# Two-layer recurrent pipeline: first layer's lead counted in steps (six) instead of groups, PE preparation work rescheduled, and the LSTM bias split moved to four partitions with on-chip DMA placement

A Trainium2 kernel in raw Bass, reviewed for correctness before it was run.

## The reference

~~~python
import numpy as np
import jax
import jax.numpy as jnp
def _softmax(x, axis=-1):
    return jax.nn.softmax(x, axis=axis)
def _gelu(x):
    return jax.nn.gelu(x, approximate=True)
def _silu(x):
    return jax.nn.silu(x)
def _sigmoid(x):
    return jax.nn.sigmoid(x)
def _layernorm(x, axis=-1, eps=1e-05):
    m = jnp.mean(x, axis=axis, keepdims=True)
    v = jnp.var(x, axis=axis, keepdims=True)
    return (x - m) / jnp.sqrt(v + eps)
def _scatter_add(tgt, idx, src, axis=0):
    return tgt.at[idx].add(src)
def _segment_sum(src, seg, n):
    return jax.ops.segment_sum(src, seg, n)
kernel_name = 'mk_cond_resid_d2_seqx_r4_ab7e6a'
def setup_inputs(seed: int=0):
    np.random.seed(seed)
    _w = jnp.asarray
    def _rec_inputs():
        import jax
        import jax.numpy as jnp
        _rk = jax.random.key(seed)
        x = -0.000125 + 0.9999 * jax.random.normal(jax.random.fold_in(_rk, 1), (8, 256, 256), jnp.float32)
        _lenS = 256 - jax.random.randint(jax.random.fold_in(_rk, 7), (8,), 0, max(1, 256 // 4) + 1, jnp.int32)
        _lenS2 = 256 - jax.random.randint(jax.random.fold_in(_rk, 8), (8,), 0, max(1, 256 // 4) + 1, jnp.int32)
        cond_1024 = -0.00493535 + 1.00056 * jax.random.normal(jax.random.fold_in(_rk, 11), (8, 256), jnp.float32)
        return (x, cond_1024)
    x, cond_1024 = _rec_inputs()
    def _L0_cond_setup():
        import jax, jax.numpy as jnp
        import numpy as np
        N, T, D, H = (64, 128, 256, 256)
        key = jax.random.key(seed)
        k1, k2, k3, k4 = jax.random.split(key, 4)
        x = jax.random.normal(k1, (N, T, D), dtype=jnp.float32)
        h0 = jax.random.normal(k2, (N, H), dtype=jnp.float32)
        Wx = jax.random.normal(k3, (D, H), dtype=jnp.float32) / np.sqrt(D)
        Wh = jax.random.normal(k4, (H, H), dtype=jnp.float32) / np.sqrt(H)
        b = jnp.zeros((H,), dtype=jnp.float32)
        return {'x': x, 'h0': h0, 'Wx': Wx, 'Wh': Wh, 'b': b}
    _L0_cond_all = _L0_cond_setup()
    _L0_cond_in = {k: v for k, v in _L0_cond_all.items() if k in ('Wx', 'Wh', 'b')}
    del _L0_cond_all
    def _L1_cond_setup():
        import jax, jax.numpy as jnp
        import numpy as np
        import math
        D = 256
        H = 256
        key = jax.random.key(seed)
        k1, k2, k3, k4 = jax.random.split(key, 4)
        x = jax.random.normal(k1, (64, 128, D), dtype=jnp.float32)
        h0 = jax.random.normal(k2, (64, H), dtype=jnp.float32)
        Wx = jax.random.normal(k3, (D, 4 * H), dtype=jnp.float32) / math.sqrt(D)
        Wh = jax.random.normal(k4, (H, 4 * H), dtype=jnp.float32) / math.sqrt(H)
        b = jnp.zeros((4 * H,), dtype=jnp.float32)
        return {'x': x, 'h0': h0, 'Wx': Wx, 'Wh': Wh, 'b': b}
    _L1_cond_all = _L1_cond_setup()
    _L1_cond_in = {k: v for k, v in _L1_cond_all.items() if k in ('Wx', 'Wh', 'b')}
    del _L1_cond_all
    return {'x': x, 'cond_1024': cond_1024, 'L0_cond_Wx': _L0_cond_in['Wx'], 'L0_cond_Wh': _L0_cond_in['Wh'], 'L0_cond_b': _L0_cond_in['b'], 'L1_cond_Wx': _L1_cond_in['Wx'], 'L1_cond_Wh': _L1_cond_in['Wh'], 'L1_cond_b': _L1_cond_in['b']}
def reference(x, cond_1024, L0_cond_Wx, L0_cond_Wh, L0_cond_b, L1_cond_Wx, L1_cond_Wh, L1_cond_b):
    import jax
    import jax.numpy as jnp
    def _L0_cond_ref(x, h0, Wx, Wh, b):
        import jax, jax.numpy as jnp
        import numpy as np
        N, T, D, H = (64, 128, 256, 256)
        xW = jnp.einsum('ntd,dh->nth', x, Wx) + b
        xW_t = jnp.swapaxes(xW, 0, 1)
        def step(prev_h, xw):
            next_h = jnp.tanh(prev_h @ Wh + xw)
            return (next_h, next_h)
        _, h_t = jax.lax.scan(step, h0, xW_t)
        return jnp.swapaxes(h_t, 0, 1)
    def _L1_cond_ref(x, h0, Wx, Wh, b):
        import jax, jax.numpy as jnp
        import numpy as np
        import math
        D = 256
        H = 256
        xz = jnp.einsum('ntd,dk->ntk', x, Wx) + b
        c0 = jnp.zeros_like(h0)
        def step(carry, xz_t):
            prev_h, prev_c = carry
            z = xz_t + prev_h @ Wh
            ai, af, ao, ag = jnp.split(z, 4, axis=1)
            i = jax.nn.sigmoid(ai)
            f = jax.nn.sigmoid(af)
            o = jax.nn.sigmoid(ao)
            g = jnp.tanh(ag)
            next_c = f * prev_c + i * g
            next_h = o * jnp.tanh(next_c)
            return ((next_h, next_c), next_h)
        _, hs = jax.lax.scan(step, (h0, c0), jnp.swapaxes(xz, 0, 1))
        return jnp.swapaxes(hs, 0, 1)
    x = x + _L0_cond_ref(x, cond_1024, L0_cond_Wx, L0_cond_Wh, L0_cond_b)
    x = x + _L1_cond_ref(x, cond_1024, L1_cond_Wx, L1_cond_Wh, L1_cond_b)
    return x
_drawn_inputs = setup_inputs
def setup_inputs(seed=0):
    import zlib
    import numpy as np
    out = dict(_drawn_inputs(seed))
    spreads = {'L0_cond_b': (0.0, 0.1), 'L1_cond_b': (0.0, 0.285)}
    factors = {}
    for name, (base, spread) in spreads.items():
        noise = np.random.default_rng([zlib.crc32(name.encode()), seed]).standard_normal(out[name].shape)
        drawn = base * np.exp(spread * noise) if base else spread * noise
        out[name] = jnp.asarray(drawn.astype(out[name].dtype))
    for name, factor in factors.items():
        out[name] = (out[name] * factor).astype(out[name].dtype)
    return out
~~~

## The kernel before

This version passed the check below.

~~~python
import concourse.bass as bass
from concourse import mybir
from contextlib import ExitStack
BATCH, T, D = 8, 256, 256
GATES = 4
TILES, LANES = 4, 32
HALVES = D // (TILES * LANES)
F = HALVES * LANES
PHASES = LANES // BATCH
GROUPS = T // PHASES
MAIN = 3 * F
SPARE = 32
WIDE = SPARE + F
SPLITS = 3
RING = 2
STEPS = RING * PHASES
LEAD = 2
LOOP_GROUPS = GROUPS - 2 * RING
def two_layer_program(nc, x, cond, rnn_wx_d, rnn_wh_d, rnn_b_d, lstm_wx_d, lstm_wh_d, lstm_b_d, out):
    fp32, bf16 = mybir.dt.float32, mybir.dt.bfloat16
    ALU = mybir.AluOpType
    TANH = mybir.ActivationFunctionType.Tanh
    COPY = mybir.ActivationFunctionType.Copy
    ctx = ExitStack()
    with ctx:
        def sbuf(name, shape, dtype=fp32):
            return ctx.enter_context(nc.sbuf_tensor(name, shape, dtype))
        def psum(name):
            return ctx.enter_context(nc.psum_tensor(name, [128, 512], fp32))
        def sem(name):
            return ctx.enter_context(nc.semaphore(name))
        rnn_wx = sbuf("rnn_wx", [128, HALVES, SPARE + TILES * F])
        rnn_wh = sbuf("rnn_wh", [128, HALVES, SPARE + TILES * F])
        lstm_wx = sbuf("lstm_wx", [128, HALVES, TILES, GATES * F])
        lstm_wh = sbuf("lstm_wh", [128, HALVES, TILES, GATES * F])
        rnn_b = sbuf("rnn_b", [128, HALVES])
        lstm_b = sbuf("lstm_b", [LANES * SPLITS, TILES * GATES * F])
        part = sbuf("part", [LANES * SPLITS, TILES * GATES * F], bf16)
        lstm_b_parts = sbuf("lstm_b_parts", [128, TILES, GATES * F], bf16)
        ones = sbuf("ones", [128, LANES], bf16)
        x_down = sbuf("x_down", [128, GROUPS, HALVES, LANES])
        cond_down = sbuf("cond_down", [128, HALVES, BATCH])
        x_in = sbuf("x_in", [128, RING, HALVES, LANES])
        x1_in = sbuf("x1_in", [128, RING, HALVES, LANES])
        rnn_h = sbuf("rnn_h", [128, STEPS, HALVES, LANES])
        lstm_h = sbuf("lstm_h", [128, PHASES, HALVES, LANES])
        rnn_z = sbuf("rnn_z", [128, HALVES, LANES])
        o_z = sbuf("o_z", [128, HALVES, LANES])
        gates = sbuf("gates", [128, 4 * HALVES, BATCH])
        tanh_o = sbuf("tanh_o", [128, HALVES, BATCH])
        terms = sbuf("terms", [128, 2 * HALVES, BATCH])
        y_down = sbuf("y_down", [128, RING, HALVES, LANES])
        rnn_acc = [psum(f"rnn_acc{r}") for r in range(RING)]
        lstm_acc = [psum(f"lstm_acc{r}") for r in range(RING)]
        o_acc = [psum(f"o_acc{r}") for r in range(RING)]
        lstm_z = psum("lstm_z")[:, 0:3 * HALVES * LANES].rearrange("q (k c) -> q k c", c=LANES)
        states = psum("states")[:, 0:2 * HALVES * BATCH].rearrange("q (k b) -> q k b", b=BATCH)
        new_c, tanh_c = states[:, 0:HALVES], states[:, HALVES:]
        x_loaded = sem("x_loaded")
        x_rest_loaded = sem("x_rest_loaded")
        cond_loaded = sem("cond_loaded")
        rnn_wx_loaded = sem("rnn_wx_loaded")
        rnn_wh_loaded = sem("rnn_wh_loaded")
        lstm_wx_loaded = sem("lstm_wx_loaded")
        lstm_wh_loaded = sem("lstm_wh_loaded")
        rnn_b_loaded = sem("rnn_b_loaded")
        lstm_b_loaded = sem("lstm_b_loaded")
        slot_free = [sem(f"slot_free{r}") for r in range(RING)]
        rnn_w_zeroed = sem("rnn_w_zeroed")
        b_zeroed = sem("b_zeroed")
        parts_zeroed = sem("parts_zeroed")
        b_step = sem("b_step")
        lstm_b_ready = sem("lstm_b_ready")
        ones_ready = sem("ones_ready")
        rnn_h_zeroed = sem("rnn_h_zeroed")
        lstm_h_zeroed = sem("lstm_h_zeroed")
        lstm_wx_scaled = sem("lstm_wx_scaled")
        lstm_wh_scaled = sem("lstm_wh_scaled")
        rnn_z_ready = sem("rnn_z_ready")
        rnn_z_turned = sem("rnn_z_turned")
        rnn_h_ready = sem("rnn_h_ready")
        x1_ready = sem("x1_ready")
        lstm_z_ready = sem("lstm_z_ready")
        lstm_z_turned = sem("lstm_z_turned")
        o_z_ready = sem("o_z_ready")
        o_z_turned = sem("o_z_turned")
        gates_ready = sem("gates_ready")
        terms_ready = sem("terms_ready")
        c_ready = sem("c_ready")
        tanh_c_ready = sem("tanh_c_ready")
        lstm_h_ready = sem("lstm_h_ready")
        y_ready = sem("y_ready")
        x_in_ready = sem("x_in_ready")
        FIRST_X = LEAD + 1
        def cols(p):
            return slice(BATCH * (p % PHASES), BATCH * (p % PHASES + 1))
        block = ctx.enter_context(nc.Block())
        @block.sync
        def _(sp):
            sp.dma_start(x_down[:, 0:FIRST_X], x[:, 0:FIRST_X]).then_inc(x_loaded, 16)
            sp.dma_start(rnn_wx[:, :, SPARE:], rnn_wx_d).then_inc(rnn_wx_loaded, 16)
            sp.dma_start(rnn_wh[:, :, SPARE:], rnn_wh_d).then_inc(rnn_wh_loaded, 16)
            sp.dma_start(lstm_wx[:], lstm_wx_d).then_inc(lstm_wx_loaded, 16)
            sp.dma_start(lstm_wh[:], lstm_wh_d).then_inc(lstm_wh_loaded, 16)
            sp.dma_start(x_down[:, FIRST_X:GROUPS], x[:, FIRST_X:GROUPS]).then_inc(x_rest_loaded, 16)
            def store(g, r):
                sp.wait_ge(y_ready, g * PHASES + PHASES)
                sp.dma_start(out[:, bass.ds(g, 1)], y_down[:, r:r + 1]).then_inc(slot_free[r], 16)
            with sp.Fori(0, GROUPS // RING) as n:
                for r in range(RING):
                    store(n * RING + r, r)
            for r in range(RING):
                sp.wait_ge(slot_free[r], 16 + 16 * GROUPS // RING)
        @block.gpsimd
        def _(pool):
            nc.gpsimd.memset(lstm_b_parts[:], 0.0).then_inc(parts_zeroed, 1)
            def add_x1(x_group, r, p):
                nc.gpsimd.tensor_tensor(x1_in[:, r, :, cols(p)], x_group[:, :, cols(p)],
                                        rnn_h[:, (PHASES * r + p + 1) % STEPS, :, cols(p + 1)],
                                        ALU.add).then_inc(x1_ready, 1)
            def copy_x(g, r):
                nc.gpsimd.tensor_copy(x_in[:, r], x_down[:, bass.ds(g, 1)].rearrange("q o k c -> q (o k) c")) \
                    .then_inc(x_in_ready, 1)
            def period(g, r, rnn=True, next_x=True):
                for p in range(PHASES):
                    if rnn:
                        if p == 0:
                            pool.wait_ge(x_in_ready, g + 1)
                            pool.wait_ge(x1_ready, (g + LEAD) * PHASES)
                        pool.wait_ge(rnn_h_ready, (g + LEAD) * PHASES + p + 2)
                        pool.wait_ge(y_ready, g * PHASES + p + 1)
                        add_x1(x_in[:, r], r, p)
                    if next_x and p == 0:
                        copy_x(g + LEAD + 1, (r + LEAD + 1) % RING)
            pool.wait_ge(x_loaded, 16)
            for g in range(LEAD):
                for p in range(PHASES):
                    pool.wait_ge(rnn_h_ready, g * PHASES + p + 2)
                    add_x1(x_down[:, g], g, p)
            copy_x(LEAD, 0)
            pool.wait_ge(x_rest_loaded, 16)
            with pool.Fori(0, LOOP_GROUPS // RING) as n:
                for r in range(RING):
                    period(n * RING + r, r)
            for g in range(LOOP_GROUPS, GROUPS - LEAD):
                period(g, g % RING, next_x=g + LEAD + 1 < GROUPS)
        @block.scalar
        def _(act):
            act.dma_start(cond_down[:], cond).then_inc(cond_loaded, 16)
            act.dma_start(rnn_b[:], rnn_b_d).then_inc(rnn_b_loaded, 16)
            act.wait_ge(b_zeroed, 1)
            for n in range(SPLITS):
                act.dma_start(lstm_b[LANES * n:LANES * n + 1], lstm_b_d).then_inc(lstm_b_loaded, 16)
            act.wait_ge(cond_loaded, 16)
            act.wait_ge(rnn_h_zeroed, 1)
            nc.scalar.activation(rnn_h[:, 0, :, cols(0)], cond_down[:], COPY).then_inc(rnn_h_ready, 1)
            def rnn_tanh(s, r, p):
                slot = (PHASES * r + p + 1) % STEPS
                act.wait_ge(rnn_z_turned, s + 1)
                for k in range(HALVES):
                    last = nc.scalar.activation(rnn_h[:, slot, k, cols(p + 1)], rnn_z[:, k, cols(p)], TANH,
                                                bias=rnn_b[:, k:k + 1])
                last.then_inc(rnn_h_ready, 1)
            def period(g, r, rnn=True):
                for p in range(PHASES):
                    t = g * PHASES + p
                    act.wait_ge(lstm_z_turned, t + 1)
                    nc.scalar.activation(gates[:, 0:3 * HALVES], lstm_z[:, :, cols(p)], TANH).then_inc(gates_ready, 1)
                    act.wait_ge(o_z_turned, t + 1)
                    nc.scalar.activation(tanh_o[:], o_z[:, :, cols(p)], TANH)
                    act.wait_ge(c_ready, t + 2)
                    nc.scalar.activation(tanh_c, new_c, TANH, scale=0.5).then_inc(tanh_c_ready, 1)
                    if rnn:
                        rnn_tanh((g + LEAD) * PHASES + p, r, p)
            act.wait_ge(rnn_b_loaded, 16)
            for s in range(STEPS):
                rnn_tanh(s, s // PHASES, s % PHASES)
            with act.Fori(0, LOOP_GROUPS // RING) as n:
                for r in range(RING):
                    period(n * RING + r, r)
            for g in range(LOOP_GROUPS, GROUPS):
                period(g, g % RING, rnn=g + LEAD < GROUPS)
        @block.vector
        def _(dve):
            nc.vector.memset(rnn_h[:], 0.0).then_inc(rnn_h_zeroed, 1)
            nc.vector.memset(lstm_b[:], 0.0).then_inc(b_zeroed, 1)
            nc.vector.memset(ones[:], 0.0).then_inc(ones_ready, 1)
            dve.wait_ge(ones_ready, 1)
            for n in range(SPLITS):
                nc.vector.memset(ones[LANES * n:LANES * n + 1], 1.0).then_inc(ones_ready, 1)
            nc.vector.memset(rnn_wx[:, :, 0:SPARE], 0.0).then_inc(rnn_w_zeroed, 1)
            nc.vector.memset(rnn_wh[:, :, 0:SPARE], 0.0).then_inc(rnn_w_zeroed, 1)
            nc.vector.memset(lstm_h[:], 0.0).then_inc(lstm_h_zeroed, 1)
            nc.vector.memset(gates[:, 3 * HALVES:], 0.0).then_inc(c_ready, 1)
            for r in range(RING):
                nc.vector.memset(y_down[:, r], 0.0).then_inc(slot_free[r], 16)
            dve.wait_ge(cond_loaded, 16)
            dve.wait_ge(lstm_h_zeroed, 1)
            nc.vector.tensor_scalar(lstm_h[:, 0, :, cols(0)], cond_down[:], 2.0, None, ALU.mult).then_inc(lstm_h_ready, 1)
            def rnn_turn(s, r):
                dve.wait_ge(rnn_z_ready, s + 1)
                nc.vector.transpose(rnn_z[:].rearrange("q k c -> q (k c)"), rnn_acc[r][:, SPARE:WIDE]).then_inc(rnn_z_turned, 1)
            def scale(w, sigmoid, tanh, signal):
                for columns, factor in ((slice(0, 2 * F), sigmoid), (slice(2 * F, MAIN), tanh),
                                        (slice(MAIN, GATES * F), sigmoid)):
                    if factor != 1.0:
                        nc.vector.tensor_scalar(w[:, :, columns], w[:, :, columns], factor, None, ALU.mult) \
                            .then_inc(signal, 1)
            def period(n, g, r, rnn=True):
                for p in range(PHASES):
                    t = g * PHASES + p
                    dve.wait_ge(lstm_z_ready, t + 1)
                    nc.vector.transpose(lstm_z.rearrange("q k c -> q (k c)"), lstm_acc[r][:, 0:MAIN]) \
                        .then_inc(lstm_z_turned, 1)
                    dve.wait_ge(o_z_ready, t + 1)
                    nc.vector.transpose(o_z[:].rearrange("q k c -> q (k c)"), o_acc[r][:, SPARE:WIDE]) \
                        .then_inc(o_z_turned, 1)
                    dve.wait_ge(gates_ready, t + 1)
                    nc.vector.scalar_tensor_tensor(out=terms[:], in0=gates[:, 0:2 * HALVES], scalar=1.0,
                                                   in1=gates[:, 2 * HALVES:4 * HALVES],
                                                   op0=ALU.add, op1=ALU.mult).then_inc(terms_ready, 1)
                    dve.wait_ge(terms_ready, t + 1)
                    def update_c(out):
                        return nc.vector.scalar_tensor_tensor(out=out, in0=terms[:, HALVES:], scalar=0.5,
                                                              in1=terms[:, 0:HALVES], op0=ALU.mult, op1=ALU.add)
                    update_c(new_c).then_inc(c_ready, 1)
                    update_c(gates[:, 3 * HALVES:])
                    dve.wait_ge(tanh_c_ready, t + 1)
                    h = lstm_h[:, (p + 1) % PHASES, :, cols(p + 1)]
                    nc.vector.scalar_tensor_tensor(out=h, in0=tanh_o[:], scalar=1.0,
                                                   in1=tanh_c, op0=ALU.add, op1=ALU.mult).then_inc(lstm_h_ready, 1)
                    if p == 0:
                        dve.wait_ge(slot_free[r], n * 16 + 16)
                    dve.wait_ge(x1_ready, t + 1)
                    dve.wait_ge(lstm_h_ready, t + 2)
                    nc.vector.scalar_tensor_tensor(out=y_down[:, r, :, cols(p)], in0=h, scalar=0.5,
                                                   in1=x1_in[:, r, :, cols(p)],
                                                   op0=ALU.mult, op1=ALU.add).then_inc(y_ready, 1)
                    if rnn:
                        rnn_turn((g + LEAD) * PHASES + p, r)
            chain = [0]
            def link(instruction):
                instruction.then_inc(b_step, 1)
                chain[0] += 1
                dve.wait_ge(b_step, chain[0])
            def split(n, b, parts, signal):
                row = slice(LANES * n, LANES * n + 1)
                if n + 1 < SPLITS:
                    link(nc.vector.tensor_copy(part[:, 0:b.shape[-1]], b))
                    nc.vector.tensor_copy(parts[row], part[row, 0:b.shape[-1]]).then_inc(signal, 1)
                    link(nc.vector.tensor_tensor(b, b, part[:, 0:b.shape[-1]], ALU.subtract))
                else:
                    nc.vector.tensor_copy(parts[row], b[row]).then_inc(signal, 1)
            b_gates = lstm_b[:].rearrange("q (j n) -> q j n", j=TILES)
            b_parts = lstm_b_parts[:].rearrange("q j n -> q (j n)")
            for s in range(STEPS):
                rnn_turn(s, s // PHASES)
                if s == 0:
                    dve.wait_ge(lstm_b_loaded, 16 * SPLITS)
                    link(nc.vector.tensor_scalar(b_gates[:, :, 0:2 * F], b_gates[:, :, 0:2 * F], 0.5, None, ALU.mult))
                    link(nc.vector.tensor_scalar(b_gates[:, :, MAIN:], b_gates[:, :, MAIN:], 0.5, None, ALU.mult))
                    dve.wait_ge(parts_zeroed, 1)
                if 1 <= s < 1 + SPLITS:
                    split(s - 1, lstm_b[:], b_parts, lstm_b_ready)
                if s == 4:
                    dve.wait_ge(lstm_wx_loaded, 16)
                    for k in range(HALVES):
                        scale(lstm_wx[:, k], 0.5, 1.0, lstm_wx_scaled)
                if s == 5:
                    dve.wait_ge(lstm_wh_loaded, 16)
                    for k in range(HALVES):
                        scale(lstm_wh[:, k], 0.25, 0.5, lstm_wh_scaled)
            with dve.Fori(0, LOOP_GROUPS // RING) as n:
                for r in range(RING):
                    period(n, n * RING + r, r)
            for g in range(LOOP_GROUPS, GROUPS):
                period(g // RING, g, g % RING, rnn=g + LEAD < GROUPS)
        @block.tensor
        def _(pe):
            def add_product(acc, stationary, columns, start=False):
                m = stationary.shape[-1]
                for j in range(TILES):
                    moving = columns(j)
                    last = nc.tensor.matmul(acc[LANES * j:LANES * j + m, 0:moving.shape[-1]], stationary, moving,
                                            start=start, stop=True, skip_group_check=True,
                                            tile_position=(0, LANES * j))
                return last
            def rnn_columns(w):
                return lambda j: w[:, F * j:F * j + WIDE]
            def main_columns(w):
                return lambda j: w[:, j, 0:MAIN]
            def o_columns(w):
                return lambda j: w[:, j, MAIN - SPARE:MAIN + F]
            def rnn_input(r, stationary):
                for k in range(HALVES):
                    add_product(rnn_acc[r], stationary[:, k], rnn_columns(rnn_wx[:, k]), start=k == 0)
            def lstm_input(r, k, acc, columns):
                add_product(acc[r], x1_in[:, r, k], columns(lstm_wx[:, k]), start=k == 0)
            def lstm_bias(r, acc, columns):
                add_product(acc[r], ones[:], columns(lstm_b_parts[:]))
            def rnn_step(s, r, p):
                slot, m = PHASES * r + p, BATCH * (p + 1)
                pe.wait_ge(rnn_h_ready, s + 1)
                for k in range(HALVES):
                    last = add_product(rnn_acc[r], rnn_h[:, slot, k, 0:m], rnn_columns(rnn_wh[:, k]))
                last.then_inc(rnn_z_ready, 1)
            def lstm_step(t, r, p):
                m = BATCH * (p + 1)
                pe.wait_ge(lstm_h_ready, t + 1)
                for acc, columns, signal in ((lstm_acc, main_columns, lstm_z_ready), (o_acc, o_columns, o_z_ready)):
                    for k in range(HALVES):
                        last = add_product(acc[r], lstm_h[:, p, k, 0:m], columns(lstm_wh[:, k]))
                    last.then_inc(signal, 1)
            def prepare_lstm(part, r):
                if part < HALVES:
                    lstm_input(r, part, lstm_acc, main_columns)
                elif part == HALVES:
                    for k in range(HALVES):
                        lstm_input(r, k, o_acc, o_columns)
                if part == 1:
                    lstm_bias(r, lstm_acc, main_columns)
                if part == 2:
                    lstm_bias(r, o_acc, o_columns)
            def period(g, r, rnn=True, next_rnn=True, next_lstm=True):
                nxt = (r + 1) % RING
                for p in range(PHASES):
                    lstm_step(g * PHASES + p, r, p)
                    if rnn:
                        rnn_step((g + LEAD) * PHASES + p, r, p)
                    if next_lstm:
                        if p == 0:
                            pe.wait_ge(x1_ready, (g + 2) * PHASES)
                        prepare_lstm(p, nxt)
                    if next_rnn and p == PHASES - 1:
                        pe.wait_ge(x_in_ready, g + 2)
                        rnn_input(nxt, x_in[:, nxt])
            pe.wait_ge(x_loaded, 16)
            pe.wait_ge(rnn_w_zeroed, 2)
            pe.wait_ge(rnn_wx_loaded, 16)
            rnn_input(0, x_down[:, 0])
            rnn_input(1, x_down[:, 1])
            pe.wait_ge(rnn_wh_loaded, 16)
            for s in range(STEPS):
                rnn_step(s, s // PHASES, s % PHASES)
                if s == PHASES:
                    rnn_input(0, x_down[:, LEAD])
                    pe.wait_ge(lstm_wx_scaled, 2 * HALVES)
                    pe.wait_ge(x1_ready, PHASES)
                if s == PHASES + 1:
                    pe.wait_ge(lstm_b_ready, SPLITS)
                    pe.wait_ge(ones_ready, 1 + SPLITS)
                if s >= PHASES:
                    prepare_lstm(s - PHASES, 0)
            pe.wait_ge(lstm_wh_scaled, 3 * HALVES)
            with pe.Fori(0, LOOP_GROUPS // RING) as n:
                for r in range(RING):
                    period(n * RING + r, r)
            for g in range(LOOP_GROUPS, GROUPS):
                period(g, g % RING, rnn=g + LEAD < GROUPS, next_rnn=g + LEAD + 1 < GROUPS,
                       next_lstm=g + 1 < GROUPS)
def kernel(x, cond_1024, L0_cond_Wx, L0_cond_Wh, L0_cond_b, L1_cond_Wx, L1_cond_Wh, L1_cond_b):
    import numpy as np
    import concourse.bacc as bacc
    from concourse.bass_utils import run_bass_kernel_spmd
    def down(a):
        return a.reshape(TILES, HALVES, LANES, *a.shape[1:]).swapaxes(1, 2).reshape(TILES * LANES, HALVES, *a.shape[1:])
    def by_tile(w):
        w = w.reshape(*w.shape[:-1], -1, TILES, F)
        w = w[..., [0, 1, 3, 2], :, :] if w.shape[-3] == GATES else w
        w = np.moveaxis(w, -2, -3)
        return w.reshape(*w.shape[:-3], TILES, -1)
    def weights(w):
        return by_tile(down(np.asarray(w)))
    xt = np.asarray(x).reshape(BATCH, GROUPS, PHASES, D).transpose(3, 1, 2, 0).reshape(D, GROUPS, LANES)
    arrays = {
        "x": down(xt).transpose(0, 2, 1, 3),
        "cond": down(np.asarray(cond_1024).T),
        "rnn_wx": down(np.asarray(L0_cond_Wx)), "rnn_wh": down(np.asarray(L0_cond_Wh)),
        "rnn_b": down(np.asarray(L0_cond_b)),
        "lstm_wx": weights(L1_cond_Wx), "lstm_wh": weights(L1_cond_Wh),
        "lstm_b": by_tile(np.asarray(L1_cond_b)[None]).reshape(1, -1),
    }
    arrays = {f"{name}_dram": np.ascontiguousarray(a) for name, a in arrays.items()}
    nc = bacc.Bacc("TRN2", target_bir_lowering=False, num_devices=1)
    args = [nc.dram_tensor(name, a.shape, mybir.dt.from_np(a.dtype), kind="ExternalInput").ap()
            for name, a in arrays.items()]
    out = nc.dram_tensor("y_dram", (TILES * LANES, GROUPS, HALVES, LANES), mybir.dt.float32, kind="ExternalOutput").ap()
    two_layer_program(nc, *args, out)
    got = run_bass_kernel_spmd(nc, [arrays], core_ids=[0]).results[0]["y_dram"]
    got = got.reshape(TILES, LANES, GROUPS, HALVES, PHASES, BATCH).transpose(5, 2, 4, 0, 3, 1)
    return np.ascontiguousarray(got.reshape(BATCH, T, D))
~~~

## The change

The RNN layer now runs six steps ahead of the LSTM layer instead of eight, so the prologue is shorter while a ring of two groups still serves both layers. Inside each period the PE's preparation is spread out: RNN input at phase 0, LSTM bias at phase 1, and one half of the LSTM input at each of phases 2 and 3. The LSTM bias is loaded once as four rows, scaled and split into three bf16 parts there, and three small DMAs place the parts on rows 0, 32 and 64 of `lstm_b_parts`.

~~~diff
--- before.py
+++ after.py
@@ -13,9 +13,9 @@
 WIDE = SPARE + F
 SPLITS = 3
 RING = 2
 STEPS = RING * PHASES
-LEAD = 2
+LEAD = 6
 LOOP_GROUPS = GROUPS - 2 * RING
 def two_layer_program(nc, x, cond, rnn_wx_d, rnn_wh_d, rnn_b_d, lstm_wx_d, lstm_wh_d, lstm_b_d, out):
     fp32, bf16 = mybir.dt.float32, mybir.dt.bfloat16
     ALU = mybir.AluOpType
@@ -33,10 +33,10 @@
         rnn_wh = sbuf("rnn_wh", [128, HALVES, SPARE + TILES * F])
         lstm_wx = sbuf("lstm_wx", [128, HALVES, TILES, GATES * F])
         lstm_wh = sbuf("lstm_wh", [128, HALVES, TILES, GATES * F])
         rnn_b = sbuf("rnn_b", [128, HALVES])
-        lstm_b = sbuf("lstm_b", [LANES * SPLITS, TILES * GATES * F])
-        part = sbuf("part", [LANES * SPLITS, TILES * GATES * F], bf16)
+        lstm_b = sbuf("lstm_b", [TILES, GATES * F])
+        b_split = sbuf("b_split", [TILES, SPLITS, GATES * F], bf16)
         lstm_b_parts = sbuf("lstm_b_parts", [128, TILES, GATES * F], bf16)
         ones = sbuf("ones", [128, LANES], bf16)
         x_down = sbuf("x_down", [128, GROUPS, HALVES, LANES])
         cond_down = sbuf("cond_down", [128, HALVES, BATCH])
@@ -66,9 +66,8 @@
         rnn_b_loaded = sem("rnn_b_loaded")
         lstm_b_loaded = sem("lstm_b_loaded")
         slot_free = [sem(f"slot_free{r}") for r in range(RING)]
         rnn_w_zeroed = sem("rnn_w_zeroed")
-        b_zeroed = sem("b_zeroed")
         parts_zeroed = sem("parts_zeroed")
         b_step = sem("b_step")
         lstm_b_ready = sem("lstm_b_ready")
         ones_ready = sem("ones_ready")
@@ -90,11 +89,13 @@
         tanh_c_ready = sem("tanh_c_ready")
         lstm_h_ready = sem("lstm_h_ready")
         y_ready = sem("y_ready")
         x_in_ready = sem("x_in_ready")
-        FIRST_X = LEAD + 1
+        FIRST_X = 3
         def cols(p):
             return slice(BATCH * (p % PHASES), BATCH * (p % PHASES + 1))
+        def place(s):
+            return s // PHASES % RING, s % PHASES
         block = ctx.enter_context(nc.Block())
         @block.sync
         def _(sp):
             sp.dma_start(x_down[:, 0:FIRST_X], x[:, 0:FIRST_X]).then_inc(x_loaded, 16)
@@ -113,78 +114,78 @@
                 sp.wait_ge(slot_free[r], 16 + 16 * GROUPS // RING)
         @block.gpsimd
         def _(pool):
             nc.gpsimd.memset(lstm_b_parts[:], 0.0).then_inc(parts_zeroed, 1)
-            def add_x1(x_group, r, p):
+            pool.wait_ge(parts_zeroed, 1)
+            pool.wait_ge(b_step, 1 + 2 * SPLITS)
+            for n in range(SPLITS):
+                pool.dma_start(lstm_b_parts[LANES * n:LANES * n + 1], b_split[:, n]).then_inc(lstm_b_ready, 16)
+            def add_x1(x_group, s):
+                r, p = place(s)
                 nc.gpsimd.tensor_tensor(x1_in[:, r, :, cols(p)], x_group[:, :, cols(p)],
-                                        rnn_h[:, (PHASES * r + p + 1) % STEPS, :, cols(p + 1)],
-                                        ALU.add).then_inc(x1_ready, 1)
+                                        rnn_h[:, (s + 1) % STEPS, :, cols(p + 1)], ALU.add).then_inc(x1_ready, 1)
             def copy_x(g, r):
                 nc.gpsimd.tensor_copy(x_in[:, r], x_down[:, bass.ds(g, 1)].rearrange("q o k c -> q (o k) c")) \
                     .then_inc(x_in_ready, 1)
-            def period(g, r, rnn=True, next_x=True):
-                for p in range(PHASES):
-                    if rnn:
-                        if p == 0:
-                            pool.wait_ge(x_in_ready, g + 1)
-                            pool.wait_ge(x1_ready, (g + LEAD) * PHASES)
-                        pool.wait_ge(rnn_h_ready, (g + LEAD) * PHASES + p + 2)
-                        pool.wait_ge(y_ready, g * PHASES + p + 1)
-                        add_x1(x_in[:, r], r, p)
-                    if next_x and p == 0:
-                        copy_x(g + LEAD + 1, (r + LEAD + 1) % RING)
+            def period(g, r, steps=PHASES, next_x=True):
+                for p in range(steps):
+                    if p == 2:
+                        pool.wait_ge(x_in_ready, g + 2)
+                        pool.wait_ge(x1_ready, (g + 2) * PHASES)
+                    pool.wait_ge(rnn_h_ready, g * PHASES + p + LEAD + 2)
+                    add_x1(x_in[:, place(PHASES * r + p + LEAD)[0]], PHASES * r + p + LEAD)
+                    if next_x and p == 2:
+                        copy_x(g + 3, (r + 1) % RING)
             pool.wait_ge(x_loaded, 16)
-            for g in range(LEAD):
-                for p in range(PHASES):
-                    pool.wait_ge(rnn_h_ready, g * PHASES + p + 2)
-                    add_x1(x_down[:, g], g, p)
-            copy_x(LEAD, 0)
+            for s in range(LEAD):
+                pool.wait_ge(rnn_h_ready, s + 2)
+                add_x1(x_down[:, s // PHASES], s)
+            copy_x(1, 1)
+            copy_x(2, 0)
+            pool.wait_ge(x_in_ready, 2)
             pool.wait_ge(x_rest_loaded, 16)
             with pool.Fori(0, LOOP_GROUPS // RING) as n:
                 for r in range(RING):
                     period(n * RING + r, r)
-            for g in range(LOOP_GROUPS, GROUPS - LEAD):
-                period(g, g % RING, next_x=g + LEAD + 1 < GROUPS)
+            for g in range(LOOP_GROUPS, GROUPS - 1):
+                period(g, g % RING, steps=min(PHASES, T - LEAD - g * PHASES), next_x=g + 3 < GROUPS)
         @block.scalar
         def _(act):
             act.dma_start(cond_down[:], cond).then_inc(cond_loaded, 16)
             act.dma_start(rnn_b[:], rnn_b_d).then_inc(rnn_b_loaded, 16)
-            act.wait_ge(b_zeroed, 1)
-            for n in range(SPLITS):
-                act.dma_start(lstm_b[LANES * n:LANES * n + 1], lstm_b_d).then_inc(lstm_b_loaded, 16)
+            act.dma_start(lstm_b[:], lstm_b_d).then_inc(lstm_b_loaded, 16)
             act.wait_ge(cond_loaded, 16)
             act.wait_ge(rnn_h_zeroed, 1)
             nc.scalar.activation(rnn_h[:, 0, :, cols(0)], cond_down[:], COPY).then_inc(rnn_h_ready, 1)
-            def rnn_tanh(s, r, p):
-                slot = (PHASES * r + p + 1) % STEPS
-                act.wait_ge(rnn_z_turned, s + 1)
+            def rnn_tanh(done, s):
+                p = s % PHASES
+                act.wait_ge(rnn_z_turned, done)
                 for k in range(HALVES):
-                    last = nc.scalar.activation(rnn_h[:, slot, k, cols(p + 1)], rnn_z[:, k, cols(p)], TANH,
+                    last = nc.scalar.activation(rnn_h[:, (s + 1) % STEPS, k, cols(p + 1)], rnn_z[:, k, cols(p)], TANH,
                                                 bias=rnn_b[:, k:k + 1])
                 last.then_inc(rnn_h_ready, 1)
-            def period(g, r, rnn=True):
+            def period(g, r, rnn_steps=PHASES):
                 for p in range(PHASES):
                     t = g * PHASES + p
                     act.wait_ge(lstm_z_turned, t + 1)
                     nc.scalar.activation(gates[:, 0:3 * HALVES], lstm_z[:, :, cols(p)], TANH).then_inc(gates_ready, 1)
                     act.wait_ge(o_z_turned, t + 1)
                     nc.scalar.activation(tanh_o[:], o_z[:, :, cols(p)], TANH)
                     act.wait_ge(c_ready, t + 2)
                     nc.scalar.activation(tanh_c, new_c, TANH, scale=0.5).then_inc(tanh_c_ready, 1)
-                    if rnn:
-                        rnn_tanh((g + LEAD) * PHASES + p, r, p)
+                    if p < rnn_steps:
+                        rnn_tanh(t + LEAD + 1, PHASES * r + p + LEAD)
             act.wait_ge(rnn_b_loaded, 16)
-            for s in range(STEPS):
-                rnn_tanh(s, s // PHASES, s % PHASES)
+            for s in range(LEAD):
+                rnn_tanh(s + 1, s)
             with act.Fori(0, LOOP_GROUPS // RING) as n:
                 for r in range(RING):
                     period(n * RING + r, r)
             for g in range(LOOP_GROUPS, GROUPS):
-                period(g, g % RING, rnn=g + LEAD < GROUPS)
+                period(g, g % RING, rnn_steps=T - LEAD - g * PHASES)
         @block.vector
         def _(dve):
             nc.vector.memset(rnn_h[:], 0.0).then_inc(rnn_h_zeroed, 1)
-            nc.vector.memset(lstm_b[:], 0.0).then_inc(b_zeroed, 1)
             nc.vector.memset(ones[:], 0.0).then_inc(ones_ready, 1)
             dve.wait_ge(ones_ready, 1)
             for n in range(SPLITS):
                 nc.vector.memset(ones[LANES * n:LANES * n + 1], 1.0).then_inc(ones_ready, 1)
@@ -196,18 +197,19 @@
                 nc.vector.memset(y_down[:, r], 0.0).then_inc(slot_free[r], 16)
             dve.wait_ge(cond_loaded, 16)
             dve.wait_ge(lstm_h_zeroed, 1)
             nc.vector.tensor_scalar(lstm_h[:, 0, :, cols(0)], cond_down[:], 2.0, None, ALU.mult).then_inc(lstm_h_ready, 1)
-            def rnn_turn(s, r):
-                dve.wait_ge(rnn_z_ready, s + 1)
-                nc.vector.transpose(rnn_z[:].rearrange("q k c -> q (k c)"), rnn_acc[r][:, SPARE:WIDE]).then_inc(rnn_z_turned, 1)
+            def rnn_turn(done, s):
+                dve.wait_ge(rnn_z_ready, done)
+                nc.vector.transpose(rnn_z[:].rearrange("q k c -> q (k c)"), rnn_acc[place(s)[0]][:, SPARE:WIDE]) \
+                    .then_inc(rnn_z_turned, 1)
             def scale(w, sigmoid, tanh, signal):
                 for columns, factor in ((slice(0, 2 * F), sigmoid), (slice(2 * F, MAIN), tanh),
                                         (slice(MAIN, GATES * F), sigmoid)):
                     if factor != 1.0:
                         nc.vector.tensor_scalar(w[:, :, columns], w[:, :, columns], factor, None, ALU.mult) \
                             .then_inc(signal, 1)
-            def period(n, g, r, rnn=True):
+            def period(n, g, r, rnn_steps=PHASES):
                 for p in range(PHASES):
                     t = g * PHASES + p
                     dve.wait_ge(lstm_z_ready, t + 1)
                     nc.vector.transpose(lstm_z.rearrange("q k c -> q (k c)"), lstm_acc[r][:, 0:MAIN]) \
@@ -235,47 +237,36 @@
                     dve.wait_ge(lstm_h_ready, t + 2)
                     nc.vector.scalar_tensor_tensor(out=y_down[:, r, :, cols(p)], in0=h, scalar=0.5,
                                                    in1=x1_in[:, r, :, cols(p)],
                                                    op0=ALU.mult, op1=ALU.add).then_inc(y_ready, 1)
-                    if rnn:
-                        rnn_turn((g + LEAD) * PHASES + p, r)
+                    if p < rnn_steps:
+                        rnn_turn(t + LEAD + 1, PHASES * r + p + LEAD)
             chain = [0]
             def link(instruction):
                 instruction.then_inc(b_step, 1)
                 chain[0] += 1
                 dve.wait_ge(b_step, chain[0])
-            def split(n, b, parts, signal):
-                row = slice(LANES * n, LANES * n + 1)
+            dve.wait_ge(lstm_b_loaded, 16)
+            for gates_of_b in (lstm_b[:, 0:2 * F], lstm_b[:, MAIN:]):
+                link(nc.vector.tensor_scalar(gates_of_b, gates_of_b, 0.5, None, ALU.mult))
+            for n in range(SPLITS):
+                link(nc.vector.tensor_copy(b_split[:, n], lstm_b[:]))
                 if n + 1 < SPLITS:
-                    link(nc.vector.tensor_copy(part[:, 0:b.shape[-1]], b))
-                    nc.vector.tensor_copy(parts[row], part[row, 0:b.shape[-1]]).then_inc(signal, 1)
-                    link(nc.vector.tensor_tensor(b, b, part[:, 0:b.shape[-1]], ALU.subtract))
-                else:
-                    nc.vector.tensor_copy(parts[row], b[row]).then_inc(signal, 1)
-            b_gates = lstm_b[:].rearrange("q (j n) -> q j n", j=TILES)
-            b_parts = lstm_b_parts[:].rearrange("q j n -> q (j n)")
-            for s in range(STEPS):
-                rnn_turn(s, s // PHASES)
-                if s == 0:
-                    dve.wait_ge(lstm_b_loaded, 16 * SPLITS)
-                    link(nc.vector.tensor_scalar(b_gates[:, :, 0:2 * F], b_gates[:, :, 0:2 * F], 0.5, None, ALU.mult))
-                    link(nc.vector.tensor_scalar(b_gates[:, :, MAIN:], b_gates[:, :, MAIN:], 0.5, None, ALU.mult))
-                    dve.wait_ge(parts_zeroed, 1)
-                if 1 <= s < 1 + SPLITS:
-                    split(s - 1, lstm_b[:], b_parts, lstm_b_ready)
-                if s == 4:
+                    link(nc.vector.tensor_tensor(lstm_b[:], lstm_b[:], b_split[:, n], ALU.subtract))
+            for s in range(LEAD):
+                rnn_turn(s + 1, s)
+                if s == 2:
                     dve.wait_ge(lstm_wx_loaded, 16)
                     for k in range(HALVES):
                         scale(lstm_wx[:, k], 0.5, 1.0, lstm_wx_scaled)
-                if s == 5:
-                    dve.wait_ge(lstm_wh_loaded, 16)
-                    for k in range(HALVES):
-                        scale(lstm_wh[:, k], 0.25, 0.5, lstm_wh_scaled)
+            dve.wait_ge(lstm_wh_loaded, 16)
+            for k in range(HALVES):
+                scale(lstm_wh[:, k], 0.25, 0.5, lstm_wh_scaled)
             with dve.Fori(0, LOOP_GROUPS // RING) as n:
                 for r in range(RING):
                     period(n, n * RING + r, r)
             for g in range(LOOP_GROUPS, GROUPS):
-                period(g // RING, g, g % RING, rnn=g + LEAD < GROUPS)
+                period(g // RING, g, g % RING, rnn_steps=T - LEAD - g * PHASES)
         @block.tensor
         def _(pe):
             def add_product(acc, stationary, columns, start=False):
                 m = stationary.shape[-1]
@@ -293,71 +284,64 @@
                 return lambda j: w[:, j, MAIN - SPARE:MAIN + F]
             def rnn_input(r, stationary):
                 for k in range(HALVES):
                     add_product(rnn_acc[r], stationary[:, k], rnn_columns(rnn_wx[:, k]), start=k == 0)
-            def lstm_input(r, k, acc, columns):
-                add_product(acc[r], x1_in[:, r, k], columns(lstm_wx[:, k]), start=k == 0)
-            def lstm_bias(r, acc, columns):
-                add_product(acc[r], ones[:], columns(lstm_b_parts[:]))
-            def rnn_step(s, r, p):
-                slot, m = PHASES * r + p, BATCH * (p + 1)
-                pe.wait_ge(rnn_h_ready, s + 1)
+            def lstm_bias(r, start):
+                for acc, columns in ((lstm_acc, main_columns), (o_acc, o_columns)):
+                    add_product(acc[r], ones[:], columns(lstm_b_parts[:]), start=start)
+            def lstm_input(r, k, start=False):
+                for acc, columns in ((lstm_acc, main_columns), (o_acc, o_columns)):
+                    add_product(acc[r], x1_in[:, r, k], columns(lstm_wx[:, k]), start=start)
+            def rnn_step(ready, s):
+                r, p = place(s)
+                pe.wait_ge(rnn_h_ready, ready)
                 for k in range(HALVES):
-                    last = add_product(rnn_acc[r], rnn_h[:, slot, k, 0:m], rnn_columns(rnn_wh[:, k]))
+                    last = add_product(rnn_acc[r], rnn_h[:, s % STEPS, k, 0:BATCH * (p + 1)], rnn_columns(rnn_wh[:, k]))
                 last.then_inc(rnn_z_ready, 1)
             def lstm_step(t, r, p):
                 m = BATCH * (p + 1)
                 pe.wait_ge(lstm_h_ready, t + 1)
                 for acc, columns, signal in ((lstm_acc, main_columns, lstm_z_ready), (o_acc, o_columns, o_z_ready)):
                     for k in range(HALVES):
                         last = add_product(acc[r], lstm_h[:, p, k, 0:m], columns(lstm_wh[:, k]))
                     last.then_inc(signal, 1)
-            def prepare_lstm(part, r):
-                if part < HALVES:
-                    lstm_input(r, part, lstm_acc, main_columns)
-                elif part == HALVES:
-                    for k in range(HALVES):
-                        lstm_input(r, k, o_acc, o_columns)
-                if part == 1:
-                    lstm_bias(r, lstm_acc, main_columns)
-                if part == 2:
-                    lstm_bias(r, o_acc, o_columns)
-            def period(g, r, rnn=True, next_rnn=True, next_lstm=True):
-                nxt = (r + 1) % RING
+            def period(g, r, rnn_steps=PHASES, next_rnn=True, next_lstm=True):
                 for p in range(PHASES):
-                    lstm_step(g * PHASES + p, r, p)
-                    if rnn:
-                        rnn_step((g + LEAD) * PHASES + p, r, p)
-                    if next_lstm:
-                        if p == 0:
-                            pe.wait_ge(x1_ready, (g + 2) * PHASES)
-                        prepare_lstm(p, nxt)
-                    if next_rnn and p == PHASES - 1:
+                    t = g * PHASES + p
+                    lstm_step(t, r, p)
+                    if p < rnn_steps:
+                        rnn_step(t + LEAD + 1, PHASES * r + p + LEAD)
+                    if next_rnn and p == 0:
                         pe.wait_ge(x_in_ready, g + 2)
-                        rnn_input(nxt, x_in[:, nxt])
+                        rnn_input(r, x_in[:, r])
+                    if next_lstm and p == 1:
+                        lstm_bias((r + 1) % RING, start=True)
+                    if next_lstm and p == 2:
+                        pe.wait_ge(x1_ready, (g + 2) * PHASES)
+                    if next_lstm and p >= 2:
+                        lstm_input((r + 1) % RING, p - 2)
             pe.wait_ge(x_loaded, 16)
             pe.wait_ge(rnn_w_zeroed, 2)
             pe.wait_ge(rnn_wx_loaded, 16)
             rnn_input(0, x_down[:, 0])
             rnn_input(1, x_down[:, 1])
             pe.wait_ge(rnn_wh_loaded, 16)
-            for s in range(STEPS):
-                rnn_step(s, s // PHASES, s % PHASES)
+            for s in range(LEAD):
+                rnn_step(s + 1, s)
                 if s == PHASES:
-                    rnn_input(0, x_down[:, LEAD])
                     pe.wait_ge(lstm_wx_scaled, 2 * HALVES)
                     pe.wait_ge(x1_ready, PHASES)
-                if s == PHASES + 1:
-                    pe.wait_ge(lstm_b_ready, SPLITS)
-                    pe.wait_ge(ones_ready, 1 + SPLITS)
                 if s >= PHASES:
-                    prepare_lstm(s - PHASES, 0)
+                    lstm_input(0, s - PHASES, start=s == PHASES)
+            pe.wait_ge(ones_ready, 1 + SPLITS)
+            pe.wait_ge(lstm_b_ready, 16 * SPLITS)
+            lstm_bias(0, start=False)
             pe.wait_ge(lstm_wh_scaled, 3 * HALVES)
             with pe.Fori(0, LOOP_GROUPS // RING) as n:
                 for r in range(RING):
                     period(n * RING + r, r)
             for g in range(LOOP_GROUPS, GROUPS):
-                period(g, g % RING, rnn=g + LEAD < GROUPS, next_rnn=g + LEAD + 1 < GROUPS,
+                period(g, g % RING, rnn_steps=T - LEAD - g * PHASES, next_rnn=g + 2 < GROUPS,
                        next_lstm=g + 1 < GROUPS)
 def kernel(x, cond_1024, L0_cond_Wx, L0_cond_Wh, L0_cond_b, L1_cond_Wx, L1_cond_Wh, L1_cond_b):
     import numpy as np
     import concourse.bacc as bacc
@@ -377,9 +361,9 @@
         "cond": down(np.asarray(cond_1024).T),
         "rnn_wx": down(np.asarray(L0_cond_Wx)), "rnn_wh": down(np.asarray(L0_cond_Wh)),
         "rnn_b": down(np.asarray(L0_cond_b)),
         "lstm_wx": weights(L1_cond_Wx), "lstm_wh": weights(L1_cond_Wh),
-        "lstm_b": by_tile(np.asarray(L1_cond_b)[None]).reshape(1, -1),
+        "lstm_b": by_tile(np.asarray(L1_cond_b)),
     }
     arrays = {f"{name}_dram": np.ascontiguousarray(a) for name, a in arrays.items()}
     nc = bacc.Bacc("TRN2", target_bir_lowering=False, num_devices=1)
     args = [nc.dram_tensor(name, a.shape, mybir.dt.from_np(a.dtype), kind="ExternalInput").ap()
~~~

## The check

The check is the build for the chip, then a run in the instruction-level simulator with its race detector on. The run must end, and the outputs must be finite and agree with the reference within bounds. The ways it can end:

A. it passes
B. a data race: two accesses to the same memory (SBUF, PSUM or DRAM) that nothing orders, a PSUM bank conflict among them
C. a semaphore race: a wait that different increments can meet, or an increment or clear that is not ordered with a wait and can change what the wait sees
D. deadlock or hang: instructions wait on each other for ever, whether the build finds the cycle, the simulator stops, or the run times out
E. NaN or inf turns up in an output or on the way
F. wrong values: finite, but they differ from the reference by more than the check allows
G. a read of memory that was never written or still holds another tile's data, or an access out of bounds
H. the build refuses the kernel: no space, an operand or instruction that the hardware rules do not allow, or a check of the builder such as low-precision accumulation
I. the chip stops the program with an error

## The review, before the run

The constants are PHASES 4, RING 2, STEPS 8, LEAD 6, GROUPS 64. In period g, phase p, t = 4g+p and the RNN step is s = t+6. Phases 0 and 1 therefore serve group g+1, and phases 2 and 3 serve group g+2.

**x1_in without the `y_ready` wait (most exposed removal).**
- `add_x1(s)` overwrites what y(s-8) read. Pool waits `rnn_h_ready` >= s+2, which needs tanh(s) and so `rnn_turn(s)`. DVE issues that turn after y(s-6), two steps later than y(s-8).
- This relies on in-order completion within an engine. The earlier version relied on it too: `tanh_o` is written with no increment and read under `tanh_c_ready`.
- PE reads group G at phases 2 and 3 of period G-1. The overwrite with s = 4G+8 needs the PE step in period G, phase 2. Safe.
- Read after write: the PE wait `(g + 2) * PHASES` equals 6+4g+2 adds, which is all of group g+1.

**x_in.**
- Copies before phase 2 of period g number 2+g, which matches `x_in_ready, g + 2` on both Pool and PE.
- Copy g+3 goes into slot (g+1)%2. Pool's own reads of that slot end at phase 1 and are covered by `x1_ready` >= 4g+8.
- PE read that slot at phase 0 of period g-1. Pool has since waited for an RNN step issued in period g.

**rnn_h.** Slot (s+1)%8 was last read by `add_x1(s-8)` and `rnn_step(s-7)`. `rnn_turn(s)` follows y(s-6), which waited `x1_ready` >= s-5. Safe.

**PSUM.**
- All eight banks are used, as before.
- `rnn_input(r, ...)` at phase 0 restarts `rnn_acc[r]`. PE has already waited `rnn_h_ready` >= 4g+7, so turn 4g+3 is finished. The concurrent turn 4g+6 reads the other bank.
- `lstm_bias(..., start=True)` at phase 1 follows `lstm_h_ready` >= 4g+2, so DVE's transposes of step 4g-1 are over.
- The bias matmul covers 32 rows of each quadrant and all 192 or 96 columns. Later `start=False` products therefore accumulate everywhere, as the Trainium skill's PSUM page requires.
- The prologue starts with `lstm_input(0, 0, start=True)` and adds the bias last without start. The sum is the same.

**Bias path.**
- `b_step` totals 2 scales + 3 copies + 2 subtractions = 7, equal to `1 + 2 * SPLITS`. The seventh is the last `b_split` write.
- The parts memset is waited on before the DMAs. PE waits for the full 48 on `lstm_b_ready`, so no partial count is used.
- `by_tile` on a flat 1024 vector gives (4, 256) in i, f, g, o order, matching `lstm_b` and the scaled ranges.
- All of `lstm_b` is loaded, so the dropped memset is not missed.

**Deadlock.**
- DVE finishes the bias chain before its first turn and needs only loads issued early by ACT. Pool then proceeds.
- The PE wait for four x1 values at s == 4 needs only tanh(3).
- In steady state, add 4g+7 needs the PE step at phase 1, before PE's phase 2 wait.

**Tail.**
- Pool does 6 + 62·4 + 2 = 256 adds. `rnn_steps` is 10, 6, 2, -2 for g = 60..63, so PE, ACT and DVE also stop at step 255.
- Group 63 is copied in period 60 and consumed by PE in period 61 under a wait for 63. The last LSTM preparation waits for x1 = 256, which is reached.

**Other counts.** `lstm_wx_scaled` reaches 4, `lstm_wh_scaled` 6 and `ones_ready` 4, all as awaited. `x_down` groups 0 to 2 are within FIRST_X. Numerics change only in summation order.

**Least trusted place.** `pool.dma_start(lstm_b_parts[LANES * n:LANES * n + 1], b_split[:, n])` has a [1, 4, 256] destination and a [4, 256] source. The element order agrees, and each side takes its partitions from dim 0. Only a builder check demanding equal shapes would refuse it. The DMA notes in the Trainium skill treat the two sides' patterns separately, so acceptance is likelier.

Chances: A 0.80, B 0.05, C 0.02, D 0.02, E 0.01, F 0.02, G 0.01, H 0.06, I 0.01.

Forecast: A

## The result

The version passed the check.

## An earlier try

An earlier version of this change failed with a data race:

~~~text
RaceCondition: Single-core race (core 0)
READ(x_in) without proper synchronization with prior op WRITE(x_in) which is Pool instruction #16, but this READ is only synchronized with Pool instructions through #13.
Prior Instruction I-112 :  PL TensorCopy out=[dt.float32@x_in_set+64:[[128, 128], [1, 64]]] in=[dt.float32@x_down_set+64:[[4096, 128], [1, 64]]]  update:S[x_in_ready]++1
Current Instruction I-127 :  PL TensorTensor wait:S[rnn_h_ready]>=R[Pool_tmp_124] out=[dt.float32@x1_in_set+80:[[128, 128], [32, 2], [1, 8]]] in=[dt.float32@x_in_set+80:[[128, 128], [32, 2], [1, 8]], dt.float32@rnn_h_set+472:[[512, 128], [32, 2], [1, 8]]] op=AluOpType.add  update:S[x1_ready]++1
~~~

From that version to this one:

~~~diff
--- before.py
+++ after.py
@@ -141,6 +141,7 @@
                 add_x1(x_down[:, s // PHASES], s)
             copy_x(1, 1)
             copy_x(2, 0)
+            pool.wait_ge(x_in_ready, 2)
             pool.wait_ge(x_rest_loaded, 16)
             with pool.Fori(0, LOOP_GROUPS // RING) as n:
                 for r in range(RING):
@@ -257,9 +258,9 @@
                     dve.wait_ge(lstm_wx_loaded, 16)
                     for k in range(HALVES):
                         scale(lstm_wx[:, k], 0.5, 1.0, lstm_wx_scaled)
-                if s >= 4:
-                    dve.wait_ge(lstm_wh_loaded, 16)
-                    scale(lstm_wh[:, s - 4], 0.25, 0.5, lstm_wh_scaled)
+            dve.wait_ge(lstm_wh_loaded, 16)
+            for k in range(HALVES):
+                scale(lstm_wh[:, k], 0.25, 0.5, lstm_wh_scaled)
             with dve.Fori(0, LOOP_GROUPS // RING) as n:
                 for r in range(RING):
                     period(n, n * RING + r, r)
@@ -284,12 +285,12 @@
             def rnn_input(r, stationary):
                 for k in range(HALVES):
                     add_product(rnn_acc[r], stationary[:, k], rnn_columns(rnn_wx[:, k]), start=k == 0)
-            def lstm_bias(r):
+            def lstm_bias(r, start):
                 for acc, columns in ((lstm_acc, main_columns), (o_acc, o_columns)):
-                    add_product(acc[r], ones[:], columns(lstm_b_parts[:]), start=True)
-            def lstm_input(r, k):
+                    add_product(acc[r], ones[:], columns(lstm_b_parts[:]), start=start)
+            def lstm_input(r, k, start=False):
                 for acc, columns in ((lstm_acc, main_columns), (o_acc, o_columns)):
-                    add_product(acc[r], x1_in[:, r, k], columns(lstm_wx[:, k]))
+                    add_product(acc[r], x1_in[:, r, k], columns(lstm_wx[:, k]), start=start)
             def rnn_step(ready, s):
                 r, p = place(s)
                 pe.wait_ge(rnn_h_ready, ready)
@@ -313,7 +314,7 @@
                         pe.wait_ge(x_in_ready, g + 2)
                         rnn_input(r, x_in[:, r])
                     if next_lstm and p == 1:
-                        lstm_bias((r + 1) % RING)
+                        lstm_bias((r + 1) % RING, start=True)
                     if next_lstm and p == 2:
                         pe.wait_ge(x1_ready, (g + 2) * PHASES)
                     if next_lstm and p >= 2:
@@ -326,14 +327,14 @@
             pe.wait_ge(rnn_wh_loaded, 16)
             for s in range(LEAD):
                 rnn_step(s + 1, s)
-                if s == PHASES - 1:
-                    pe.wait_ge(ones_ready, 1 + SPLITS)
-                    pe.wait_ge(lstm_b_ready, 16 * SPLITS)
-                    lstm_bias(0)
+                if s == PHASES:
                     pe.wait_ge(lstm_wx_scaled, 2 * HALVES)
+                    pe.wait_ge(x1_ready, PHASES)
                 if s >= PHASES:
-                    pe.wait_ge(x1_ready, PHASES)
-                    lstm_input(0, s - PHASES)
+                    lstm_input(0, s - PHASES, start=s == PHASES)
+            pe.wait_ge(ones_ready, 1 + SPLITS)
+            pe.wait_ge(lstm_b_ready, 16 * SPLITS)
+            lstm_bias(0, start=False)
             pe.wait_ge(lstm_wh_scaled, 3 * HALVES)
             with pe.Fori(0, LOOP_GROUPS // RING) as n:
                 for r in range(RING):
~~~

## Why

**The `x_in` hand-off on Pool.** The earlier try decides this place. The refused read starts at `x_in_set+80`, which is slot 1 (64) plus `cols(2)` (16). The `rnn_h_set+472` operand is slot 7 (448) plus `cols(3)` (24). Both belong to s = 6, which is trip 0, r = 0, p = 0 of Pool's loop. The write is `copy_x(1, 1)`: its source is `x_down_set+64` and its target is slot 1.

In steady state, phases 0 and 1 of period g read group g+1. They are covered by the wait `x_in_ready, g + 2` that the previous period made at phase 2, whose value there is g+1, and copies 1 to g+1 are exactly that many. Period 0 has no previous period. Its own phase 2 wait comes after the reads for s = 6 and s = 7.

The line `pool.wait_ge(x_in_ready, 2)` after `copy_x(2, 0)` fills that gap: two copies, two increments. Without it, program order on Pool alone stood between the copy and the read, and the detector refused that. The repair also moved the `lstm_wh` scaling and the prologue's `lstm_bias`. Neither touches `x_in`, so the wait is what answers the message.

**`x1_in` without the old `y_ready` wait.** `add_x1(s)` overwrites what y(s-8) read. Pool waits for `rnn_h_ready` at s+2, so tanh(s) is over, and therefore `rnn_turn(s)`. DVE issues that turn after y(s-6), which leaves two steps of margin.

On the PE side, group G is read at phases 2 and 3 of period G-1, and group 0 in the prologue. The first overwrite, s = 4G+8, needs the PE step at phase 2 of period G. The margin would be gone if a turn were issued before the y that frees its slot. That variant was not run.

**`rnn_acc`.** `rnn_input(r, x_in[:, r])` at phase 0 restarts the bank of group g. PE has just waited for `rnn_h_ready` at 4g+7, so every turn through 4g+5 is over, and the last turn of group g is 4g+3. DVE's next turn, 4g+6, reads the other bank.

**LSTM accumulators.** In a period the bias opens the next group with `start=True` at phase 1, and both input halves follow without start. In the prologue the order is reversed: `start=s == PHASES` opens with the first input half, and `lstm_bias(0, start=False)` comes last. Each group has one starting product per accumulator, made of four matmuls in four different quadrants. A `start=True` on that late bias call would have overwritten the input products; this was not run.

**Bias path.** `b_step` reaches 2 + 3 + 2 = 7, equal to `1 + 2 * SPLITS`. PE waits for `16 * SPLITS`, the full total of three DMAs, so a partial count cannot let it go. The build took the [1, 4, 256] destination with the [4, 256] source.

**Progress and tail.** PE's phase 2 wait for 4g+8 values of x1 needs step 4g+7, which PE issued at phase 1 of the same period. Pool makes 6 + 62·4 + 2 = 256 adds, and the other engines stop at step 255 through `rnn_steps`.

**Not settled.** A single report of the earlier run is shown, so it says nothing on whether the other two edits were needed. That the removed `y_ready` wait was redundant is supported by the pass and by the reading above; no run isolates it.

## On a chip

The pass leaves open the chip's own timing, above all the `x1_in` reuse, where the completion of a later DVE transpose stands for earlier DVE reads being over. The Trainium skill's PSUM page, which calls the VectorE queue strict FIFO, supports that reading, but no run on a chip is shown.

## The review in hindsight

The forecast was right. The deciding steps were the `x1_in` chain ("DVE issues that turn after y(s-6), two steps later than y(s-8)") and the counts for `b_step`, `lstm_b_ready` and the tail. The build also accepted the DMA named as least trusted.

There is one real gap. Under `x_in` the review says "Copies before phase 2 of period g number 2+g, which matches `x_in_ready, g + 2` on both Pool and PE." Pool already reads `x_in` at phases 0 and 1, before that wait. In period 0 the phase 0 read (s = 6) is covered by the prologue line `pool.wait_ge(x_in_ready, 2)` alone, and the review never mentions it. The phase 1 read (s = 7) is also ordered through PE, which waits for `x_in_ready` at phase 0 before it issues RNN step 7. The check as written would have passed the earlier version too, which raced exactly there. Tracing s = 6 back to `copy_x(1, 1)` would have shown the line's purpose.

## What to carry to other kernels

When a loop's wait covers reads made early in the next trip, look at the first trip separately: check that the prologue makes the wait that a preceding trip would have made, or that another chain of waits orders those reads. Program order on one engine was not enough for the race detector here, since a Pool copy followed by a Pool read of the same bytes needed a semaphore wait. When a lead or ring distance changes, recount for each reader which wait precedes its first read, not only which wait the steady state contains.
